# A change to a kernel

A Trainium2 kernel in raw Bass. Each change is traced through the code before it is run; then its result is given, and at the end why.

## The inputs

From the reference program:

~~~python
kernel_name = 'mk_adj_resnorm_d4_adj_r2_0249e4'
~~~

The reference program's inputs, by name, type and shape:

~~~text
x: float32 [8, 1024, 128]
adj: float32 [1024, 1024]
L0_gnn_weight: float32 [128, 128]
L0_gnn_bias: float32 [128]
L1_gnn_q: float32 [128, 128]
L1_gnn_k: float32 [128, 128]
L1_gnn_v: float32 [128, 128]
L2_gnn_g_w: float32 [257]
L2_gnn_g_b: float32 []
L2_gnn_weight: float32 [128, 128]
L2_gnn_bias: float32 [128]
L3_gnn_weight: float32 [3, 1, 128, 128]
L3_gnn_bias: float32 [1, 1, 128]
~~~

## The kernel

This version passes the check below. Parts that the changes do not touch are left out, as marked.

~~~python
import concourse.bass as bass
from concourse import mybir
from contextlib import ExitStack
import numpy as np
F32 = mybir.dt.float32
F16 = mybir.dt.float16
U32 = mybir.dt.uint32
ALU = mybir.AluOpType
ACT = mybir.ActivationFunctionType
AX = mybir.AxisListType
B, N, D = 8, 1024, 128
P = 128
C = N // P
HALF = 512
# ... lines 15 to 24 left out
ADJ_UP = 256.0
LO_UP = 2048.0
P_UP = 16.0
Y0_DOWN = 1.0 / 1024
Y2_DOWN = 1.0 / 1024
TANH_CAP = 8.0
ROOT, ARG, SHIFT = 5, 6, 7
# ... lines 32 to 35 left out
END = 4
# ... lines 37 to 39 left out
RING = 4
AHEAD = 3
class Count:
    def __init__(self, eng, sem, b, per):
        self.eng, self.sem, self.base, self.per, self.n = eng, sem, b * per, per, 0
# ... lines 45 to 47 left out
    def wait(self):
        self.eng.wait_ge(self.sem, self.base + self.n)
# ... lines 50 to 52 left out
    def end(self):
        assert self.n == self.per, (self.n, self.per)
# ... lines 55 to 57 left out
def adj_resnorm(nc, x, adj, adj_t, w_first, w2, w3, rows, out):
    ctx = ExitStack()
    with ctx:
        def sb(name, shape, dt=F32):
            return ctx.enter_context(nc.sbuf_tensor(name, shape, dt))
        def ps(name, shape):
            return ctx.enter_context(nc.psum_tensor(name, shape, F32))
        def sem(name):
            return ctx.enter_context(nc.semaphore(name))
# ... lines 67 to 72 stand in the diff
        w2_sb = sb("w2_sb", [P, D])
        w0s, ms, vs, w2s = (sb(n_, [P, 2, D], F16) for n_ in ("w0s", "ms", "vs", "w2s"))
        w3s = sb("w3s", [P, 3, 2, D], F16)
        wjp = sb("wjp", [P, 4])
        bias = sb("bias", [P, 5 * D + 2])
        b0_bc, b2_bc, b3_bc, wj_bc, wi_bc = (bias[:, j * D:(j + 1) * D] for j in range(5))
# ... lines 79 to 85 stand in the diff
        xmax, xpow, xinv, c_y0 = (sb(n_, [P, 1]) for n_ in ("xmax", "xpow", "xinv", "c_y0"))
        x0s = sb("x0s", [P, 2, C, D], F16)
        yT = sb("yT", [P, 2, N], F16)
        x1T = sb("x1T", [P, 2, N], F16)
        xts = (x1T, sb("x1Tb", [P, 2, N], F16))
        gs = (sb("g", [P, 2, N], F16), sb("gb_", [P, 2, N], F16))
        rs = sb("rs", [P, 2, N], F16)
        vhis = (sb("vhi", [P, C, AVW], F16), sb("vhib", [P, C, AVW], F16))
        vhss = (sb("vhs", [P, C, AVW], F16), sb("vhsb", [P, C, AVW], F16))
        vlos = (sb("vlo", [P, C, D], F16), sb("vlob", [P, C, D], F16))
        att = sb("att", [P, RING, N])
        p_hi, p_lo = sb("p_hi", [P, RING, N], F16), sb("p_lo", [P, RING, N], F16)
        xas = (sb("xa", [P, C, D]), sb("xb1", [P, C, D]))
        qT, kT, w0_sb, v_sb, m_sb = (xas[1][:, j] for j in range(5))
        x2s = sb("x2s", [P, 2, C, D], F16)
        one_sj = sb("one_sj", [P, C, 3], F16)
# ... lines 102 to 109 left out
        xq = sb("xq", [P, 2, N], F16)
# ... lines 111 to 118 left out
        junk = att[:].rearrange("p r n -> p (r n)").bitcast(F16)
        row_bufs = [t[:].rearrange("p c d -> p (c d)") for t in (pq, u, tmp)]
        row_bufs.append(x2s[:].rearrange("p a c d -> p (a c d)").bitcast(F32))
        r0 = ps("r0", [P, N])
        r1 = ps("r1", [P, N])
        av = ps("av", [P, 3, HALF])
        m7 = ps("m7", [P, HALF])
        r2 = av[:].rearrange("p a n -> p (a n)")[:, 0:N]
        def cd(ap):
            return ap.rearrange("p (c d) -> p c d", c=C)
# ... lines 129 to 135 stand in the diff
                 "xx_mm xb_c xb_ok y2_mm y2_hi y2_lo rr_mm p2_mm l2_c x3t_mm x3t_hi x3t_lo "
                 "r_mm r_hi r_lo p_mm p_cp u_mm u_ok t_mm q_ok q_hi q_lo o_mm fa f_c stored").split()
        names += [f"ln{k_}{end}" for k_ in range(4) for end in ("", "_r", "_v", "_a")]
        S = {n_: sem(n_) for n_ in names}
# ... lines 140 to 142 left out
        def half(h):
            return slice(h * HALF, (h + 1) * HALF)
        def chunk(c):
            return slice(c * P, (c + 1) * P)
        def half_chunks(h):
            return slice(h * C // 2, (h + 1) * C // 2)
# ... lines 149 to 152 left out
        def y2_src(b, h):
            if is_first(b, B - 1):
                return r1[:, half(h)]
            return r0[:, half(1)] if is_first(b, B - 2) and h == 1 else m7[:]
# ... lines 157 to 159 left out
        def _(sp):
            sp.dma_start(x0[:], x[0]).then_inc(S["x_in"], 16)
            for c in range(C):
                sp.dma_start(adjT[:, c, :], adj_t[chunk(c)]).then_inc(adj_in[c], 16)
                if c == 0:
                    sp.dma_start(xas[1][:, 0:4], w_first).then_inc(S["wq_in"], 16)
            sp.dma_start(x0_of(1)[:], x[1]).then_inc(S["x1_in"], 16)
            sp.dma_start(bias[:], rows.partition_broadcast(P)).then_inc(S["bc_in"], 16)
            for c in range(C):
# ... lines 169 to 171 left out
                if c >= len(row_bufs):
                    sp.wait_ge(S["deg_ok"], c - len(row_bufs) + 1)
                sp.dma_start(row_bufs[c % len(row_bufs)], adj[chunk(c)]).then_inc(row_in[c], 16)
# ... lines 175 to 185 left out
            for h, (first, end) in enumerate(END_PARTS):
                sp.wait_ge(S["ln3_v"], h + 1)
                sp.wait_ge(S["ln3_a"], B + h)
                sp.dma_start(out_v[B - 1][:, first:end], z_end.outb[:, first:end]).then_inc(S["stored"], 16)
            sp.wait_ge(S["stored"], 16 * (B + 1))
        @block.gpsimd
        def _(pool):
# ... lines 193 to 208 left out
            pool.wait_ge(S["deg_ok"], C)
# ... lines 210 to 227 left out
            for h, part in enumerate(END_PARTS):
                hc = slice(*part)
# ... lines 230 to 233 left out
        def _(act):
            def copy(dst, src, scale=1.0, **more):
                return nc.scalar.activation(dst, src, ACT.Copy, scale=scale, **more)
            def x0_hi(b):
                act.wait_ge(S["x_st"], 5 * (b + 1))
                copy(x0s[:, 0], x0_of(b)[:], xinv[:]).then_inc(S["x_hi"], 1)
            for c in range(C):
                act.wait_ge(adj_in[c], 16)
                if c < C - 1:
                    copy(a_hi[:, c], adjT[:, c], ADJ_UP).then_inc(S["adj_hi"], 1)
                else:
                    for h in range(2):
                        copy(a_hi[:, c, half(h)], adjT[:, c, half(h)], ADJ_UP).then_inc(S["adj_hi"], 1)
                if c == 0:
                    x0_hi(0)
# ... lines 249 to 254 stand in the diff
                    copy(junk[:, c * N:(c + 1) * N], row_bufs[c % len(row_bufs)], accum_out=deg[:, c:c + 1]).then_inc(S["deg_ok"], 1)
            def bias_rows():
                act.wait_ge(S["bc_in"], 16)
                act.wait_ge(S["sc_ok"], 1)
                for c in range(C):
                    l_ = copy(b3_rows[:, c], b3_bc[:], root_deg[:, c:c + 1])
                l_.then_inc(S["b3_ok"], 1)
            def norm(k_, b, t, first, end=C):
                act.wait_ge(S[f"ln{k_}"], LN_LINKS[k_] * (b + 1))
                for j in range(first, end):
                    l_ = nc.scalar.activation(t[:, j], t[:, j], ACT.Identity, scale=small[:, k_, ROOT, j:j + 1],
                                              bias=small[:, k_, SHIFT, j:j + 1])
                if end == C:
                    l_.then_inc(S[f"ln{k_}_a"], 1)
            def copy_x2(b):
# ... lines 270 to 273 left out
                copy(x2s[:, 0], xas[b % 2][:], X_UP).then_inc(S["x2_hi"], 1)
            def y2_hi(b, h):
                act.wait_ge(S["y2_mm"], 2 * b + h + 1)
                copy(yT[:, 0, half(h)], y2_src(b, h), Y2_DOWN).then_inc(S["y2_hi"], 1)
            def x3t_hi(z, b, h):
                act.wait_ge(S["x3t_mm"], 2 * b + h + 1)
                copy(z.xq[:, 0, half(h)], z.acc[:, half(h)], X_UP).then_inc(S["x3t_hi"], 1)
            def r_hi(z, b, h):
                act.wait_ge(S["r_mm"], 2 * b + h + 1)
                for j in range(h * C // 2, (h + 1) * C // 2):
                    l_ = copy(z.gr[:, 0, chunk(j)], r2[:, chunk(j)], r_scale[:, j:j + 1])
                l_.then_inc(S["r_hi"], 1)
            def p_copy(z, b):
                act.wait_ge(S["p_mm"], b + 1)
                copy(z.pq[:], cd(z.acc[:]), R_DOWN * Q_DOWN).then_inc(S["p_cp"], 1)
            def q_hi(z, b, h):
# ... lines 290 to 292 left out
                for j in range(h * C // 2, (h + 1) * C // 2):
                    l_ = copy(z.xq[:, 0, chunk(j)], z.pq[:, j], q_scale[:, j:j + 1])
                l_.then_inc(S["q_hi"], 1)
            def y0_hi(b, h, src):
                act.wait_ge(S["y0_mm"], 2 * b + h + 1)
                copy(yT[:, 0, half(h)], src, Y0_DOWN).then_inc(S["y0_hi"], 1)
            def x1t_hi(b, src):
                for h in range(2):
                    act.wait_ge(S["x1t_mm"], 2 * b + h + 1)
                    copy(xts[b % 2][:, 0, half(h)], src[:, half(h)], X_UP).then_inc(S["x1t_hi"], 1)
            def g_hi(b, src):
                for h in range(2):
                    act.wait_ge(S["g_mm"], 2 * b + h + 1)
                    copy(gs[b % 2][:, 0, half(h)], src[:, half(h)], W_DOWN).then_inc(S["g_hi"], 1)
            def v_hi(b, src):
                for h in range(2):
                    act.wait_ge(S["v_mm"], 2 * b + h + 1)
                    copy(vhis[b % 2][:, half_chunks(h), 0:D], cd(src[:])[:, half_chunks(h)], W_DOWN).then_inc(S["v_hi"], 1)
            def v_scaled(b):
                act.wait_ge(S["v_hi"], 2 * (b + 1))
                copy(vhss[b % 2][:, :, 0:D], vhis[b % 2][:, :, 0:D], 1.0 / LO_UP).then_inc(S["v_s"], 1)
            def exponent(i, t):
                t8, s = i * C, t % RING
                act.wait_ge(S["s_mm"], t8 + t + 1)
                if t8 + t >= RING:
                    act.wait_ge(S["pl"], t8 + t - RING + 1)
# ... lines 319 to 325 stand in the diff
                if t8 + t >= RING:
                    act.wait_ge(S["av_mm"], t8 + t - RING + 1)
                copy(p_hi[:, s], att[:, s], 1.0 / LO_UP).then_inc(S["ph"], 1)
            def row_squares(b, h):
                act.wait_ge(S["e0_c"], row_links(b) + 2 + h)
                for j in range(h * C // 2, (h + 1) * C // 2):
# ... lines 332 to 355 stand in the diff
                p_hi_part(0, C - 1)
                x1t_hi(1, r0)
                g_hi(1, r1)
                v_hi(1, r0)
                v_scaled(1)
                for t in range(C):
                    exponent(1, t)
                    if t >= 1:
                        p_hi_part(1, t - 1)
# ... lines 365 to 372 stand in the diff
            def front(i):
                for t in range(C):
# ... lines 375 to 378 left out
                        act.wait_ge(S["p0_mm"], 2 * (i + 1))
                        y2_hi(i - 1, 0)
# ... lines 381 to 386 stand in the diff
                act.wait_ge(S["p2_mm"], i)
                y0_hi(i + 1, 0, r1[:, half(0)])
                norm(2, i - 1, x3, V_CHUNKS)
                if last:
# ... lines 391 to 394 left out
                y0_hi(i + 1, 1, r1[:, half(1)])
                r_hi(z_all, i - 1, 0)
                if last:
# ... lines 398 to 402 left out
                norm(1, i, xas[i % 2], V_CHUNKS)
                q_hi(z_all, i - 1, 0)
                if last:
# ... lines 406 to 408 left out
                norm(0, i + 1, xas[(i + 1) % 2], V_CHUNKS)
                x1t_hi(i + 1, r1)
                g_hi(i + 1, r2)
                v_hi(i + 1, r1)
                v_scaled(i + 1)
# ... lines 414 to 419 left out
            xa = xas[(B - 1) % 2]
            def last_norm(h):
                act.wait_ge(S["ln1"], LN_LINKS[1] * (B - 1) + 2 * LN_ARG[1] + 1 + h)
                for j in range(h * C // 2 + C // 4, (h + 1) * C // 2):
                    l_ = nc.scalar.activation(xa[:, j], xa[:, j], ACT.Identity, scale=small[:, 1, ROOT, j:j + 1],
                                              bias=small[:, 1, SHIFT, j:j + 1])
                l_.then_inc(S["ln1_a"], 1)
            def last_x2(h):
                act.wait_ge(S["ln1_v"], B + h)
                act.wait_ge(S["ln1_a"], B + h)
                copy(x2s[:, 0, half_chunks(h)], xa[:, half_chunks(h)], X_UP).then_inc(S["x2_hi"], 1)
# ... lines 431 to 459 left out
            for h, (first, end) in enumerate(END_PARTS):
                act.wait_ge(S["ln3"], LN_LINKS[3] * (B - 1) + 2 * LN_ARG[3] + 1 + h)
                for j in range((first + end) // 2, end):
                    l_ = nc.scalar.activation(z_end.outb[:, j], z_end.outb[:, j], ACT.Identity,
                                              scale=small[:, END, ROOT, j:j + 1], bias=small[:, END, SHIFT, j:j + 1])
                l_.then_inc(S["ln3_a"], 1)
        @block.vector
        def _(dve):
# ... lines 468 to 478 left out
            def ln_arg(k_, b, cs=slice(0, C), at=None, before=0):
                ch = Count(dve, S[f"ln{k_}"], b, LN_ARG[k_])
                ch.base, ch.n = LN_LINKS[k_] * b + before, 1
                ch.wait()
                at = k_ if at is None else at
                st, sm = stats[:, at, cs], small[:, at, :, cs]
# ... lines 485 to 500 left out
                ch.end()
            def shift(sm):
                return stt(sm[:, SHIFT], sm[:, 4], 0.5, sm[:, ROOT], ALU.mult, ALU.mult)
            def ln_begin(k_, b, src):
                ln_stats(k_, b, src)
                ln_arg(k_, b)
# ... lines 507 to 509 left out
            def ln_norm(k_, b, t):
                dve.wait_ge(S[f"ln{k_}"], LN_LINKS[k_] * (b + 1))
                sm = small[:, k_]
                for j in range(V_CHUNKS):
                    l_ = ts(t[:, j], t[:, j], sm[:, ROOT, j:j + 1], sm[:, SHIFT, j:j + 1], ALU.mult, ALU.add)
# ... lines 515 to 521 stand in the diff
                if b == 1:
                    dve.wait_ge(S["x1_in"], 16)
                else:
                    dve.wait_ge(S["x_in"], 16 * max(b, 1))
                nc.vector.tensor_reduce(xmax[:], x0_of(b)[:].rearrange("p c d -> p (c d)"), AX.X, ALU.max,
                                        apply_absolute_value=True).then_inc(S["x_max"], 1)
            def x0_scale_read(b):
                dve.wait_ge(S["x_sum"], b + 1)
                ts(xpow[:], m7[:, 4:5], MIN_MAX, None, ALU.max).then_inc(S["x_st"], 1)
            def x0_scales(b):
# ... lines 532 to 538 left out
                ch.end()
            def x0_lo(b):
                dve.wait_ge(S["x_hi"], b + 1)
                stt(x0s[:, 1], x0_of(b)[:], xinv[:], x0s[:, 0], ALU.mult, ALU.subtract).then_inc(S["x_lo"], 1)
            dve.wait_ge(S["ident_ok"], 3)
            ts(ident_up[:], ident[:], ADJ_UP, None, ALU.mult).then_inc(S["iu_ok"], 1)
            x0_max(0)
            x0_scale_read(0)
            x0_scales(0)
            w_ch = Count(dve, S["w_red"], 0, 20)
            def weights_max(first, weights):
                for j, w in enumerate(weights, first):
                    nc.vector.tensor_reduce(wmax[:, j:j + 1], w, AX.X, ALU.max,
                                            apply_absolute_value=True).then_inc(S["w_max"], 1)
            def first_max():
# ... lines 554 to 560 stand in the diff
                nc.vector.tensor_copy(w3c[:, 0], w3_sb[:, 2])
# ... lines 562 to 567 stand in the diff
                dve.wait_ge(S["w_sum"], part + 1)
                w_ch.link(ts(wpow[:, cs], m7[:, 3 * P:3 * P + n_], MIN_MAX, None, ALU.max))
                w_ch.link(ts(wpow[:, cs].bitcast(U32), wpow[:, cs].bitcast(U32), POW2_MASK, None, ALU.bitwise_and))
                w_ch.link(nc.vector.reciprocal(winv[:, cs], wpow[:, cs]))
                w_ch.link(ts(winv[:, cs], winv[:, cs], SUM_UP, None, ALU.mult))
            xw = X_UP * SUM_UP
            def first_coefs():
                ts(c_w0, wpow[:, 0:1], 1.0 / (ADJ_UP * Y0_DOWN * SUM_UP), None, ALU.mult)
                ts(c_tanh, wpow[:, 1:2], 1.0 / (X_UP * xw * W_DOWN * float(np.sqrt(float(D))) * TANH_CAP), None, ALU.mult)
                ts(c_v, wpow[:, 2:3], 1.0 / (xw * W_DOWN), None, ALU.mult)
            def second_coefs():
                ts(c_u, wpow[:, 4:5], 1.0 / xw, None, ALU.mult)
                ts(c_o, wpow[:, 4:5], 1.0 / (xw * R_DOWN * Q_DOWN * ADJ_UP), None, ALU.mult)
            def weights_split(*which):
                parts = ((w0_sb, w0s[:, 0], w0s[:, 1]), (m_sb, ms[:, 0], ms[:, 1]),
                         (v_sb, vs[:, 0], vs[:, 1]), (w2_sb[:], w2s[:, 0], w2s[:, 1]),
                         (w3c, w3s[:, :, 0], w3s[:, :, 1]))
                for j in which:
                    w, hi, lo = parts[j]
                    w_ch.link(ts(hi, w, winv[:, j:j + 1], None, ALU.mult))
                    w_ch.mark(stt(lo, w, winv[:, j:j + 1], hi, ALU.mult, ALU.subtract))
            def gate_weights():
# ... lines 590 to 597 left out
                ch.end()
                w_ch.link(ts(c_l2, wpow[:, 3:4], 1.0 / (X_UP * SUM_UP * ADJ_UP * Y2_DOWN), None, ALU.mult))
                w_ch.mark(ts(c_l2, c_l2, wr_gb[:, 0:1], None, ALU.mult))
            for c in range(C):
                parts = [slice(0, N)] if c < C - 1 else [half(0), half(1)]
                for n_, part in enumerate(parts):
                    dve.wait_ge(S["adj_hi"], c + 1 + n_)
                    stt(a_lo[:, c, part], adjT[:, c, part], ADJ_UP, a_hi[:, c, part], ALU.mult,
                        ALU.subtract).then_inc(S["adj_lo"], 1)
# ... lines 607 to 610 left out
                if c == 4:
                    weights_scale(0, slice(0, 3))
                    first_coefs()
                    weights_split(0)
            def row_scales():
                dve.wait_ge(S["dis_ok"], 1)
                tt(dis2[:], dis[:], dis[:], ALU.mult)
                stt(r_scale[:], dis[:], -R_DOWN, dis[:], ALU.mult, ALU.mult)
                stt(q_scale[:], dis[:], -1.0, dis[:], ALU.mult, ALU.mult)
                ts(eps_deg[:], deg[:], EPS, None, ALU.mult)
                nc.vector.memset(vhis[1][:, :, D:D + 1], 1.0)
                nc.vector.memset(vhss[1][:, :, D:D + 1], 1.0 / LO_UP)
                tt(root_deg[:], deg[:], dis[:], ALU.mult).then_inc(S["sc_ok"], 1)
            def split_lo(dst, src, scale, hi, name, count):
                dve.wait_ge(S[name + "_hi"], count)
                stt(dst, src, scale, hi, ALU.mult, ALU.subtract).then_inc(S[name + "_lo"], 1)
# ... lines 627 to 663 left out
            def u_part(z, b):
                dve.wait_ge(S["u_mm"], b + 1)
                if is_first(b, 0):
                    dve.wait_ge(S["b3_ok"], 1)
                stt(z.u[:], cd(r2), c_u, b3_rows[:], ALU.mult, ALU.add).then_inc(S["u_ok"], 1)
# ... lines 669 to 680 left out
            def end_sum(b, h):
                hc = half_chunks(h)
                dve.wait_ge(S["o_mm"], 2 * b + h + 1)
                stt(u[:, hc], cd(r0[:])[:, hc], c_o, u[:, hc], ALU.mult, ALU.add).then_inc(S["fa"], 1)
# ... lines 685 to 712 left out
            def x2_lo(b):
                dve.wait_ge(S["x2_hi"], b + 1)
                stt(x2s[:, 1], xas[b % 2][:], X_UP, x2s[:, 0], ALU.mult, ALU.subtract).then_inc(S["e1b"], 1)
            def mask(i, t):
                t8, s = i * C, t % RING
                dve.wait_ge(S["ex"], t8 + t + 1)
                tt(att[:, s], att[:, s], adjT[:, t, :], ALU.mult).then_inc(S["pm"], 1)
            def p_lo_part(i, t):
                t8, s = i * C, t % RING
                dve.wait_ge(S["ph"], t8 + t + 1)
                stt(p_lo[:, s], p_hi[:, s], -LO_UP, att[:, s], ALU.mult, ALU.add).then_inc(S["pl"], 1)
            def y0_lo(b, h, src):
                split_lo(yT[:, 1, half(h)], src, Y0_DOWN, yT[:, 0, half(h)], "y0", 2 * b + h + 1)
# ... lines 726 to 735 left out
            class Rows:
                def __init__(self, b):
                    self.b, self.xa = b, xas[b % 2]
                    self.ch = Count(dve, S["e0_c"], 0, row_links(b + 1) - row_links(b))
                    self.ch.base = row_links(b)
                    self.scale = small[:, 4, 2, 0:1]
                def begin(self):
                    self.ch.link(ts(self.scale, c_y0[:], c_w0, None, ALU.mult))
                def y_half(self, h, src):
                    hc = half_chunks(h)
                    dve.wait_ge(S["p0_mm"], 2 * self.b + h + 1)
                    l_ = stt(self.xa[:, hc], cd(src)[:, hc], self.scale, row(b0_bc[:], C // 2), ALU.mult, ALU.add)
                    if self.b < 2:
                        self.ch.link(l_)
                    else:
                        self.ch.mark(l_)
# ... lines 752 to 755 left out
                def arg(self):
# ... lines 757 to 764 left out
                    ch.end()
                def residual(self):
                    dve.wait_ge(S["norm_r"], self.b + 1)
                    for j in range(C):
                        l_ = stt(self.xa[:, j], self.xa[:, j], small[:, 4, ROOT, j:j + 1], x0_of(self.b)[:, j], ALU.mult, ALU.add)
                    l_.then_inc(S["e0"], 1)
                    dve.wait_ge(S["e0"], self.b + 1)
            def start():
                rows = Rows(0)
                rows.begin()
                x0_max(1)
                y0_lo(0, 0, r1[:, half(0)])
                y0_lo(0, 1, r1[:, half(1)])
                dve.wait_ge(S["bc_in"], 16)
                rows.y_half(0, r1[:])
                x0_scale_read(1)
                x0_scales(1)
                rows.stats_half(0)
                rows.y_half(1, r1[:])
# ... lines 784 to 840 stand in the diff
                ln_norm(1, 0, xas[0])
                mask(1, 2)
                p_lo_part(1, 1)
# ... lines 844 to 849 stand in the diff
                    sj_step(sj_ch, 0, k_)
                mask(1, 4)
                p_lo_part(1, 3)
                for k_ in range(2, 4):
# ... lines 854 to 859 stand in the diff
                p_lo_part(1, 6)
                p_lo_part(1, 7)
                y2_lo(0, 0)
                l2_ch = Count(dve, S["l2_c"], 0, L2_LINKS)
                sums_read(0, m7)
                sums(0)
                l2_read(l2_ch, 0, m7)
# ... lines 867 to 872 left out
                    dve.wait_ge(S["stored"], 16 * (i - 2))
                stt(outb[:], u[:], 0.0, x3[:], ALU.max, ALU.add).then_inc(S["f_c"], 1)
# ... lines 875 to 882 stand in the diff
                sums(i - 1)
                mask(i, 0)
                l2_read(l2_ch, i - 1, m7)
                if nxt:
                    x0_scales(i + 1)
                for t in range(1, C):
# ... lines 889 to 895 left out
                    if t == 5 and nxt:
                        y2_lo(i - 1, 0)
                p_lo_part(i, C - 1)
                if nxt:
                    x0_lo(i + 1)
                return l2_ch
            def back(i, l2_ch):
                last = i >= 2
                xa, xn = xas[i % 2], xas[(i + 1) % 2]
                sj_ch = Count(dve, S["sj_c"], i, 5)
                y2_lo(i - 1, 1)
                if last:
# ... lines 908 to 911 left out
                ln_begin(2, i - 1, x3)
                if last:
# ... lines 914 to 919 left out
                y0_lo(i + 1, 0, r1[:, half(0)])
                if last:
# ... lines 922 to 925 left out
                rows = Rows(i + 1)
                rows.begin()
                rows.y_half(0, r1[:])
# ... lines 929 to 932 left out
                y0_lo(i + 1, 1, r1[:, half(1)])
                r_lo(z_all, i - 1, 0)
                rows.y_half(1, r1[:])
# ... lines 936 to 938 left out
                rows.arg()
                ln_shift(1, i)
                ln_norm(1, i, xa)
                q_part(z_all, i - 1, 0)
                rows.residual()
# ... lines 944 to 949 stand in the diff
                for k_ in range(2):
                    sj_step(sj_ch, i, k_)
                x1t_lo(i + 1, r1)
                sj_step(sj_ch, i, 2)
# ... lines 954 to 962 stand in the diff
            front(B - 1)
            xa = xas[(B - 1) % 2]
# ... lines 965 to 995 left out
            ln_begin(2, B - 2, x3)
# ... lines 997 to 1005 left out
            sums_read(B - 1, av[:, 2])
# ... lines 1007 to 1044 left out
            ln_begin(3, B - 2, outb)
            ln_shift(3, B - 2)
            z = z_end
            def end_part(h, first, end):
                hc = slice(first, end)
                dve.wait_ge(S["o_mm"], 2 * B - 1 + h)
                stt(z.u[:, hc], cd((r1[:], r2)[h])[:, hc], c_o, z.u[:, hc], ALU.mult, ALU.add).then_inc(S["fa"], 1)
# ... lines 1052 to 1054 left out
                chunk_stats(END, z.outb, range(first, end)).then_inc(S["ln3"], 1)
                ln_arg(3, B - 1, hc, END, LN_ARG[3] * h)
            def end_norm(h, first, end):
                dve.wait_ge(S["ln3_r"], B + h)
                sm = small[:, END, :, first:end]
# ... lines 1060 to 1062 left out
                for j in range(first, (first + end) // 2):
# ... lines 1064 to 1067 left out
                end_part(h, *part)
            for h, part in enumerate(END_PARTS):
                end_norm(h, *part)
# ... lines 1071 to 1083 stand in the diff
                return mm(dst, s_lo, m_hi, start=False, stop=stop, skip_group_check=True)
            def transpose_half(dst, src, h):
                for j in range(h * C // 2, (h + 1) * C // 2):
                    l_ = nc.tensor.transpose(dst[:, chunk(j)], src[:, j], ident[:])
                return l_
            def project_half(dst, srcT, w_hi, w_lo, h):
                for j in range(h * C // 2, (h + 1) * C // 2):
                    l_ = split_product(dst[:, chunk(j)], srcT[:, 0, chunk(j)], srcT[:, 1, chunk(j)], w_hi, w_lo, True, True)
# ... lines 1092 to 1095 left out
            def apply_laplacian(dst, src, first, last_):
                for j in range(first, last_):
                    for m in range(C):
                        l_ = split_product(dst[:, chunk(j)], a_hi[:, m, chunk(j)], a_lo[:, m, chunk(j)],
                                           src[:, 0, chunk(m)], src[:, 1, chunk(m)], m == 0, m == C - 1)
                return l_
            def laplacian_part(dst, src, h, first, end):
                for j in range(h * C // 2, (h + 1) * C // 2):
                    for m in range(first, end):
# ... lines 1105 to 1115 stand in the diff
                        for part in range(2):
                            mm(dst[:, chunk(m if at is None else m % (C // 2))], x0s[:, part, m], ident_up[:], start=False, stop=False,
# ... lines 1118 to 1123 stand in the diff
                    pe.wait_ge(S["y2_lo"], 2 * b + 1)
                dst = m7[:] if dst is None else dst[:, half(h)]
                for m in range(m0, m0 + 2):
                    l_ = split_product(dst, x2s[:, 0, m], x2s[:, 1, m], a_hi[:, m, half(h)], a_lo[:, m, half(h)],
# ... lines 1128 to 1130 left out
            def sum_x2(dst):
                for j in range(C):
                    mm(dst[:, 0:3], x2s[:, 0, j], one_sj[:, j], start=(j == 0), stop=False, skip_group_check=True)
                    l_ = mm(dst[:, 0:2], x2s[:, 1, j], one_sj[:, j, 0:2], start=False, stop=(j == C - 1),
                            skip_group_check=True)
                l_.then_inc(S["xx_mm"], 1)
            def sums_w2(dst, b):
                pe.wait_ge(S["xb_ok"], b + 1)
                mm(dst[:, 0:P], xb[:, 0], w2_sb[:], start=True, stop=True)
                mm(dst[:, P:2 * P], xb[:, 1], w2_sb[:], start=True, stop=True).then_inc(S["rr_mm"], 1)
            def weights_sum(part, first, end):
# ... lines 1142 to 1150 stand in the diff
                        pe.wait_ge(S["adj_lo"], c + h + 1)
                    l_ = split_product(r1[:, half(h)], x0s[:, 0, c], x0s[:, 1, c], a_hi[:, c, half(h)], a_lo[:, c, half(h)],
                                       c == 0, c == C - 1)
                    if c // (C // 2) == h:
                        for part in range(2):
                            l_ = mm(r1[:, chunk(c)], x0s[:, part, c], ident_up[:], start=False, stop=False, skip_group_check=True)
                    if c == C - 1:
                        l_.then_inc(S["y0_mm"], 1)
            def layer0_half(b, h, dst):
                pe.wait_ge(S["y0_lo"], 2 * b + h + 1)
                project_half(dst, yT, w0s[:, 0], w0s[:, 1], h).then_inc(S["p0_mm"], 1)
            def row_max_sum(b):
                pe.wait_ge(S["x_max"], b + 1)
                mm(m7[:, 4:5], ones[:], xmax[:], start=True, stop=True).then_inc(S["x_sum"], 1)
            def x1_t(b, dst):
                pe.wait_ge(S["ln0_v"], b + 1)
                transpose_half(dst, xas[b % 2], 0).then_inc(S["x1t_mm"], 1)
                pe.wait_ge(S["ln0_a"], b + 1)
                transpose_half(dst, xas[b % 2], 1).then_inc(S["x1t_mm"], 1)
            def g_product(b, dst):
                xt = xts[b % 2]
                for h in range(2):
                    pe.wait_ge(S["x1t_lo"], 2 * b + h + 1)
                    split_product(dst[:, half(h)], ms[:, 0], ms[:, 1], xt[:, 0, half(h)], xt[:, 1, half(h)],
# ... lines 1175 to 1178 left out
            def scores(i, t):
                xt, g = xts[i % 2], gs[i % 2]
                dst = (r1, r0)[(t + (i == 0)) % 2]
                for h in range(2):
                    l_ = split_product(dst[:, half(h)], xt[:, 0, chunk(t)], xt[:, 1, chunk(t)],
                                       g[:, 0, half(h)], g[:, 1, half(h)], True, True)
# ... lines 1185 to 1188 left out
            def attend(i, t):
# ... lines 1190 to 1192 left out
                for j in range(C):
                    o = (j % 3) * AVW
                    acc = av[:, j // 3, o:o + D + 1]
                    mm(acc, p_hi[:, s, chunk(j)], vhi[:, t, 0:D + 1], start=(t == 0 and j % 3 == 0), stop=False,
                       skip_group_check=True)
                    mm(acc[:, 0:D], p_hi[:, s, chunk(j)], vlo[:, t, :], start=False, stop=False, skip_group_check=True)
                    l_ = mm(acc, p_lo[:, s, chunk(j)], vhs[:, t, 0:D + 1], start=False, stop=(t == C - 1),
                            skip_group_check=True)
                l_.then_inc(S["av_mm"], 1)
            def start():
                pe.wait_ge(S["w_red"], 6)
# ... lines 1204 to 1232 stand in the diff
                x1_t(1, r0)
                attend(0, 6)
# ... lines 1235 to 1241 stand in the diff
                pe.wait_ge(S["v_lo"], 4)
                scores(1, 1)
                next_scores(1, 2)
                next_scores(1, 3)
# ... lines 1246 to 1251 stand in the diff
                pe.wait_ge(S["x_st"], 11)
                pe.wait_ge(S["e1b"], 1)
# ... lines 1254 to 1265 left out
                sum_x2(m7)
                sums_w2(m7, 0)
# ... lines 1268 to 1270 left out
            def front(i):
                nxt = i < B - 1
# ... lines 1273 to 1280 left out
                if nxt:
                    pe.wait_ge(S["y2_lo"], 2 * (i - 1))
                    row_max_sum(i + 1)
                pe.wait_ge(S["e1b"], i)
                pe.wait_ge(S["y2_lo"], 2 * (i - 1))
                sum_x2(m7)
                next_scores(i, 2)
                if nxt:
                    pe.wait_ge(S["x_st"], 5 * (i + 1) + 1)
                sums_w2(m7, i - 1)
# ... lines 1291 to 1321 left out
            def back(i):
                pe.wait_ge(S["y2_lo"], 2 * i)
                pe.wait_ge(S["th"], (i + 1) * C)
                project(r0, yT, w2s[:, 0], w2s[:, 1]).then_inc(S["p2_mm"], 1)
# ... lines 1326 to 1330 left out
                transpose_half(r0, x3, 0).then_inc(S["x3t_mm"], 1)
                pe.wait_ge(S["ln2_a"], i)
                transpose_half(r0, x3, 1).then_inc(S["x3t_mm"], 1)
                adj_x0(1, C - 3)
                pe.wait_ge(S["e1a"], i + 1)
                for h in range(2):
                    pe.wait_ge(S["x3t_lo"], 2 * (i - 1) + h + 1)
                    project_half(r2, xq, w3s[:, 0, 0], w3s[:, 0, 1], h).then_inc(S["r_mm"], 1)
                project(r0, xq, w3s[:, 1, 0], w3s[:, 1, 1]).then_inc(S["p_mm"], 1)
# ... lines 1340 to 1345 left out
                project_half(r2, xq, w3s[:, 2, 0], w3s[:, 2, 1], 1).then_inc(S["u_mm"], 1)
                laplacian_part(r0, rs, 0, C // 2, C).then_inc(S["t_mm"], 1)
                apply_laplacian(r0, rs, C // 2, C).then_inc(S["t_mm"], 1)
# ... lines 1349 to 1354 left out
                laplacian_part(r0, xq, 0, C // 2, C).then_inc(S["o_mm"], 1)
# ... lines 1356 to 1358 left out
                laplacian_part(r0, xq, 1, C // 2, C).then_inc(S["o_mm"], 1)
# ... lines 1360 to 1364 left out
            def r_product(z, b):
                for h in range(2):
                    pe.wait_ge(S["x3t_lo"], 2 * b + h + 1)
                    project_half(r2, z.xq, w3s[:, 0, 0], w3s[:, 0, 1], h).then_inc(S["r_mm"], 1)
            def p_product(z):
                project(z.acc, z.xq, w3s[:, 1, 0], w3s[:, 1, 1]).then_inc(S["p_mm"], 1)
            def u_product(z, b):
# ... lines 1372 to 1374 left out
                project_half(r2, z.xq, w3s[:, 2, 0], w3s[:, 2, 1], 1).then_inc(S["u_mm"], 1)
# ... lines 1376 to 1383 left out
            project(r0, yT, w2s[:, 0], w2s[:, 1]).then_inc(S["p2_mm"], 1)
            for first in (0, 2):
                pe.wait_ge(S["e1b"], B + first // 2)
# ... lines 1387 to 1399 left out
            apply_laplacian(r0, rs, 0, C // 2).then_inc(S["t_mm"], 1)
            apply_laplacian(r0, rs, C // 2, C - 1)
            x3_t(z_end, B - 1)
            apply_laplacian(r0, rs, C - 1, C).then_inc(S["t_mm"], 1)
# ... lines 1404 to 1411 left out
            for h in range(2):
                apply_laplacian(r0, xq, h * C // 2, (h + 1) * C // 2).then_inc(S["o_mm"], 1)
            pe.wait_ge(S["q_lo"], 2 * B)
            for h, (first, end) in enumerate(END_PARTS):
                if h == 1:
                    pe.wait_ge(S["u_ok"], B)
                apply_laplacian((r1, r2)[h], z_end.xq, first, end).then_inc(S["o_mm"], 1)
# ... lines 1419 to 1445 left out
~~~

## The check

Each version is built for the chip and then run in the instruction-level simulator with its race detector on. The run must end, and the outputs must be finite and agree with the reference within bounds. A version can fail by a data race, a semaphore race, a deadlock, NaN or inf, wrong values, a read of memory that it has not written, or a refusal by the build. The simulator fills memory that was never written with NaN and refuses most reads of bytes that still belong to an earlier tile. The race detector takes semaphore waits and drains, with what follows from them, as order. Queue order serves between TensorE's matmuls and transposes, except in the row-tile case below; on another engine it does not order a compute instruction's write after an earlier compute instruction's read, whatever the distance. It also counts as data races, when nothing orders them, two engines on one PSUM bank and 32-partition quadrant, reads included; two matmuls from different row tiles of one tiling mode into one bank and quadrant; and two Pool instructions in which different Q7 cores both read or both write the same 16 partitions, the cores being counted from each operand's start partition. A wait on an engine's compute instruction covers its earlier compute instructions. Most reads of SBUF or PSUM bytes last written under another tensor's name are refused, padding included.

## Change 1, to the kernel above

~~~diff
--- before.py
+++ after.py
@@ -67,6 +67,8 @@
         adjT = sb("adjT", [P, C, N])
         a_hi = sb("a_hi", [P, C, N], F16)
         a_lo = sb("a_lo", [P, C, N], F16)
+        d_hi = sb("d_hi", [P, N], F16)
+        d_lo = sb("d_lo", [P, N], F16)
         ident = sb("ident", [P, P])
         ident_up = sb("ident_up", [P, P], F16)
         ones = sb("ones", [P, P])
@@ -79,7 +81,7 @@
         wr_gb = bias[:, 5 * D:5 * D + 2]
         wmax, wpow, winv = (sb(n_, [P, 5]) for n_ in ("wmax", "wpow", "winv"))
         coef = sb("coef", [P, 8])
-        c_w0, c_tanh, c_v, c_l2, c_u, c_o, c_exp = (coef[:, j:j + 1] for j in range(7))
+        c_w0, c_tanh, c_v, c_l2, c_u, c_o = (coef[:, j:j + 1] for j in range(6))
         deg, dis, dis2, root_deg, eps_deg, r_scale, q_scale = (sb(n_, [P, C]) for n_ in ("deg", "dis", "dis2", "root_deg", "eps_deg", "r_scale", "q_scale"))
         b3_rows = sb("b3_rows", [P, C, D])
         x0 = sb("x0", [P, C, D])
@@ -129,7 +131,7 @@
         z_all = Stage(x3, xq, rs, pq, u, outb, r0)
         z_end = Stage(cd(att[:, 0]), x1T, p_hi[:, 0:2], cd(att[:, 1]), cd(att[:, 2]), cd(att[:, 3]), r1)
         names = ("w_in bc_in wq_in iu_ok x_in x1_in ident_ok const_ok m_cp w3_c m_mm w_max w_sum w_red w_ok wj_c "
-                 "adj_hi adj_lo deg_ok sc_ok b3_ok "
+                 "dg_mm dg_hi dg_lo adj_hi adj_lo adj_up deg_ok sc_ok b3_ok "
                  "norm_sq norm_r dis_ok x_max x_sum x_st x_hi x_lo "
                  "y0_mm y0_hi y0_lo p0_mm e0_c e0 x1t_mm x1t_hi x1t_lo g_mm g_hi g_lo v_mm v_hi v_s v_lo "
                  "s_mm th ex pm ph pl av_mm e1a e1a_c x2_hi sj_c e1b "
@@ -249,6 +251,10 @@
                 if c == 1:
                     act.wait_ge(S["m_mm"], 1)
                     copy(m_sb, m7[:, 2 * P:3 * P]).then_inc(S["m_cp"], 1)
+            def scale_adj(first, last_):
+                for c in range(first, last_):
+                    act.wait_ge(S["adj_lo"], c + 1 if c < C - 1 else C + 1)
+                    copy(adjT[:, c], adjT[:, c], LO_UP * P_UP).then_inc(S["adj_up"], 1)
             def degrees(first, last_):
                 for c in range(first, last_):
                     act.wait_ge(row_in[c], 16)
@@ -319,7 +325,7 @@
                 dst = (r1, r0)[(t + (i == 0)) % 2]
                 nc.scalar.activation(att[:, s], dst[:], ACT.Tanh, scale=c_tanh).then_inc(S["th"], 1)
                 act.wait_ge(S["th"], t8 + t + 1)
-                nc.scalar.activation(att[:, s], att[:, s], ACT.Exp, scale=TANH_CAP, bias=c_exp).then_inc(S["ex"], 1)
+                nc.scalar.activation(att[:, s], att[:, s], ACT.Exp, scale=TANH_CAP).then_inc(S["ex"], 1)
             def p_hi_part(i, t):
                 t8, s = i * C, t % RING
                 act.wait_ge(S["pm"], t8 + t + 1)
@@ -332,24 +338,29 @@
                     l_ = nc.scalar.activation(tmp[:, j], xas[b % 2][:, j], ACT.Square, accum_out=small[:, 4, 0, j:j + 1])
                 l_.then_inc(S["norm_sq"], 1)
             def start():
+                scale_adj(0, 3)
                 y0_hi(0, 0, r1[:, half(0)])
                 y0_hi(0, 1, r1[:, half(1)])
+                degrees(0, 3)
                 x0_hi(1)
-                degrees(0, 4)
+                for h in range(2):
+                    act.wait_ge(S["dg_mm"], h + 1)
+                    copy(d_hi[:, half(h)], r0[:, half(h)], 1.0 / ADJ_UP).then_inc(S["dg_hi"], 1)
+                scale_adj(3, C)
+                degrees(3, 6)
                 act.wait_ge(S["p0_mm"], 2)
                 y0_hi(1, 0, m7[:])
-                degrees(4, 6)
                 norm(0, 0, xas[0], V_CHUNKS)
                 x1t_hi(0, r1)
                 degrees(6, 7)
                 g_hi(0, r2)
-                degrees(7, 8)
                 y0_hi(1, 1, av[:, 2])
                 v_hi(0, r1)
-                v_scaled(0)
-                act.wait_ge(S["const_ok"], 1)
                 for t in range(C):
                     exponent(0, t)
+                    if t == 0:
+                        v_scaled(0)
+                        degrees(7, 8)
                     if t >= 1:
                         p_hi_part(0, t - 1)
                 norm(0, 1, xas[1], V_CHUNKS)
@@ -365,8 +376,6 @@
                     if t == 1:
                         norm(1, 0, xas[0], V_CHUNKS)
                         copy_x2(0)
-                    if t == 4:
-                        bias_rows()
                 p_hi_part(1, C - 1)
                 act.wait_ge(S["p0_mm"], 4)
                 y2_hi(0, 0)
@@ -381,6 +390,8 @@
                 p_hi_part(i, C - 1)
             def back(i):
                 last = i >= 2
+                if not last:
+                    bias_rows()
                 act.wait_ge(S["y0_mm"], 2 * (i + 1))
                 x0_hi(i + 1)
                 y2_hi(i - 1, 1)
@@ -515,7 +526,7 @@
                 l_.then_inc(S[f"ln{k_}_v"], 1)
             nc.vector.memset(ones[:], 1.0)
             nc.vector.memset(one_sj[:, :, 0:1], 1.0)
-            nc.vector.memset(c_exp, float(np.log(LO_UP * P_UP)))
+            nc.vector.memset(x1T[:, 0, half(0)], 1.0)
             nc.vector.memset(vhis[0][:, :, D:D + 1], 1.0)
             nc.vector.memset(vhss[0][:, :, D:D + 1], 1.0 / LO_UP).then_inc(S["const_ok"], 1)
             def x0_max(b):
@@ -554,7 +565,7 @@
                 dve.wait_ge(S["wq_in"], 16)
                 dve.wait_ge(S["m_cp"], 1)
                 weights_max(0, (w0_sb, m_sb, v_sb))
-            def second_max():
+            def third_layer_weights():
                 ch = Count(dve, S["w3_c"], 0, 2)
                 dve.wait_ge(S["w_in"], 16 * 2)
                 tt(w3c[:, 2], w3_sb[:, 0], w3_sb[:, 1], ALU.add)
@@ -562,6 +573,7 @@
                 ch.link(stt(w3c[:, 1], w3_sb[:, 2], 4.0, w3_sb[:, 1], ALU.mult, ALU.add))
                 ch.link(tt(w3c[:, 2], w3c[:, 2], w3_sb[:, 2], ALU.add))
                 ch.end()
+            def later_max():
                 weights_max(3, (w2_sb[:], w3c.rearrange("p k d -> p (k d)")))
             def weights_scale(part, cs):
                 n_ = cs.stop - cs.start
@@ -784,57 +796,58 @@
                 rows.stats_half(1)
                 rows.arg()
                 x0_lo(1)
+                for h in range(2):
+                    split_lo(d_lo[:, half(h)], r0[:, half(h)], 1.0 / ADJ_UP, d_hi[:, half(h)], "dg", h + 1)
+                third_layer_weights()
                 rows.residual()
                 ln_begin(0, 0, xas[0])
                 weights_split(1, 2)
-                y0_lo(1, 0, m7[:])
+                later_max()
                 ln_shift(0, 0)
                 ln_norm(0, 0, xas[0])
+                y0_lo(1, 0, m7[:])
                 x1t_lo(0, r1)
                 g_lo(0, r2)
                 y0_lo(1, 1, av[:, 2])
                 v_lo(0, r1)
                 rows = Rows(1)
                 rows.begin()
+                rows.y_half(0, r2)
+                rows.y_half(1, r2)
+                dve.wait_ge(S["adj_up"], C)
                 mask(0, 0)
+                weights_scale(1, slice(3, 5))
+                second_coefs()
                 for t in range(1, C):
                     mask(0, t)
                     p_lo_part(0, t - 1)
                     if t == 1:
-                        rows.y_half(0, r2)
-                        rows.y_half(1, r2)
-                    if t == 2:
                         rows.stats_half(0)
                         rows.stats_half(1)
                         rows.arg()
+                    if t == 2:
+                        row_scales()
                     if t == 3:
-                        row_scales()
-                        second_max()
+                        rows.residual()
                     if t == 4:
-                        rows.residual()
+                        ln_begin(0, 1, xas[1])
                     if t == 5:
-                        ln_begin(0, 1, xas[1])
-                    if t == 6:
                         ln_shift(0, 1)
                         ln_norm(0, 1, xas[1])
-                        weights_scale(1, slice(3, 5))
-                        second_coefs()
+                    if t == 6:
                         gate_weights()
                 p_lo_part(0, C - 1)
                 x1t_lo(1, r0)
-                weights_split(3, 4)
-                w_ch.end()
-                x0_max(2)
                 g_lo(1, r1)
                 v_lo(1, r0)
                 row_sums(0)
                 for j in range(C):
                     l_ = attention_residual(0, j)
                 l_.then_inc(S["e1a"], 1)
-                x0_scale_read(2)
                 mask(1, 0)
                 dve.wait_ge(S["e1a"], 1)
                 ln_begin(1, 0, xas[0])
+                x0_max(2)
                 mask(1, 1)
                 p_lo_part(1, 0)
                 ln_shift(1, 0)
@@ -844,6 +857,7 @@
                 x2_lo(0)
                 mask(1, 3)
                 p_lo_part(1, 2)
+                x0_scale_read(2)
                 x0_scales(2)
                 sj_ch = Count(dve, S["sj_c"], 0, 5)
                 for k_ in range(2):
@@ -854,6 +868,8 @@
                     sj_step(sj_ch, 0, k_)
                 mask(1, 5)
                 p_lo_part(1, 4)
+                weights_split(3, 4)
+                w_ch.end()
                 mask(1, 6)
                 p_lo_part(1, 5)
                 mask(1, 7)
@@ -875,8 +891,6 @@
             def front(i):
                 nxt = i < B - 1
                 l2_ch = Count(dve, S["l2_c"], i - 1, L2_LINKS)
-                if nxt:
-                    x0_max(i + 1)
                 sums_read(i - 1, m7)
                 if nxt:
                     x0_scale_read(i + 1)
@@ -944,6 +958,7 @@
                 q_lo(z_all, i - 1, 0)
                 ln_begin(0, i + 1, xn)
                 q_part(z_all, i - 1, 1)
+                x2_lo(i)
                 ln_shift(0, i + 1)
                 ln_norm(0, i + 1, xn)
                 q_lo(z_all, i - 1, 1)
@@ -954,9 +969,10 @@
                 end_sum(i - 1, 0)
                 g_lo(i + 1, r2)
                 v_lo(i + 1, r1)
+                if i + 2 < B:
+                    x0_max(i + 2)
                 end_sum(i - 1, 1)
                 sj_step(sj_ch, i, 3)
-                x2_lo(i)
             back(1, start())
             for i in range(2, B - 1):
                 back(i, front(i))
@@ -1071,13 +1087,20 @@
         @block.tensor
         def _(pe):
             mm = nc.tensor.matmul
+            def keep_busy(n):
+                for _ in range(n):
+                    mm(r0[:, half(0)], ident_up[:], x1T[:, 0, half(0)], start=True, stop=True)
+            pe.wait_ge(S["const_ok"], 1)
+            pe.wait_ge(S["iu_ok"], 1)
+            keep_busy(9)
             pe.wait_ge(S["x_max"], 1)
-            pe.wait_ge(S["const_ok"], 1)
             mm(m7[:, 4:5], ones[:], xmax[:], start=True, stop=True).then_inc(S["x_sum"], 1)
+            keep_busy(2)
             pe.wait_ge(S["wq_in"], 16)
             pe.wait_ge(S["x_st"], 1)
             mm(m7[:, 2 * P:3 * P], qT, kT, start=True, stop=True).then_inc(S["m_mm"], 1)
             pe.wait_ge(S["ident_ok"], 3)
+            keep_busy(11)
             def split_product(dst, s_hi, s_lo, m_hi, m_lo, start, stop):
                 mm(dst, s_hi, m_hi, start=start, stop=False, skip_group_check=True)
                 mm(dst, s_hi, m_lo, start=False, stop=False, skip_group_check=True)
@@ -1105,11 +1128,21 @@
                         l_ = split_product(dst[:, chunk(j)], a_hi[:, m, chunk(j)], a_lo[:, m, chunk(j)],
                                            src[:, 0, chunk(m)], src[:, 1, chunk(m)], m == 0 and j == h * C // 2, m == C - 1)
                 return l_
-            def adj_x0(h, first=0, last_=C, dst=r1, at=None):
+            def adj_x0(h, first=0, last_=C, dst=r1, at=None, loops=True):
                 own = [m for m in range(C) if m // (C // 2) == h]
                 order = own + [m for m in range(C) if m not in own]
+                base = h * HALF
                 for n_ in range(first, last_):
                     m = order[n_]
+                    if m in own and loops:
+                        ends = (base, m * P, (m + 1) * P, base + HALF)
+                        pieces = [(a, e) for a, e in zip(ends, ends[1:]) if a < e]
+                        for x_part, hi, lo in ((0, a_hi, d_hi), (0, a_lo, d_lo), (1, a_hi, d_hi)):
+                            for a, e in pieces:
+                                src = lo[:, a:e] if a == m * P else hi[:, m, a:e]
+                                l_ = mm(dst[:, a:e], x0s[:, x_part, m], src, start=(n_ == 0 and x_part == 0 and hi is a_hi and a == base),
+                                        stop=False, skip_group_check=True)
+                        continue
                     l_ = split_product(dst[:, half(h if at is None else at)], x0s[:, 0, m], x0s[:, 1, m], a_hi[:, m, half(h)],
                                        a_lo[:, m, half(h)], n_ == 0, n_ == C - 1)
                     if m in own:
@@ -1118,6 +1151,14 @@
                                skip_group_check=True)
                 if last_ == C:
                     l_.then_inc(S["y0_mm"], 1)
+            def loop_blocks():
+                for h in range(2):
+                    for m in range(h * C // 2, (h + 1) * C // 2):
+                        dst = r0[:, chunk(m)]
+                        mm(dst, ident_up[:], a_hi[:, m, chunk(m)], start=True, stop=False, skip_group_check=True)
+                        mm(dst, ident_up[:], a_lo[:, m, chunk(m)], start=False, stop=False, skip_group_check=True)
+                        l_ = mm(dst, ident_up[:], ident_up[:], start=False, stop=True, skip_group_check=True)
+                    l_.then_inc(S["dg_mm"], 1)
             def adj_x2_part(b, part, dst=None):
                 h, m0 = part // 4, 2 * (part % 4)
                 if part == 4 and dst is None:
@@ -1142,9 +1183,8 @@
                 pe.wait_ge(S["w_max"], end)
                 mm(m7[:, 3 * P:3 * P + end - first], ones[:], wmax[:, first:end], start=True, stop=True).then_inc(S["w_sum"], 1)
             pe.wait_ge(S["x_lo"], 1)
-            pe.wait_ge(S["iu_ok"], 1)
             for c in range(C):
-                if c == 4:
+                if c == 3:
                     weights_sum(0, 0, 3)
                 for h in range(2):
                     if h == 0 or c == C - 1:
@@ -1204,29 +1244,30 @@
                 layer0_half(0, 0, r1)
                 row_max_sum(1)
                 layer0_half(0, 1, r1)
+                loop_blocks()
+                keep_busy(10)
                 pe.wait_ge(S["x_lo"], 2)
-                adj_x0(0, 0, C, m7, 0)
-                adj_x0(1, 0, 4, av[:, 2], 0)
+                adj_x0(0, 0, C, m7, 0, False)
+                adj_x0(1, 0, 4, av[:, 2], 0, False)
                 x1_t(0, r1)
-                adj_x0(1, 4, 6, av[:, 2], 0)
+                adj_x0(1, 4, 6, av[:, 2], 0, False)
                 pe.wait_ge(S["w_red"], 10)
                 g_product(0, r2)
-                adj_x0(1, 6, C, av[:, 2], 0)
+                adj_x0(1, 6, C, av[:, 2], 0, False)
                 v_product(0, r1)
                 pe.wait_ge(S["g_lo"], 2)
                 scores(0, 0)
+                layer0_half(1, 0, r2)
+                layer0_half(1, 1, r2)
+                weights_sum(1, 3, 5)
                 pe.wait_ge(S["v_lo"], 2)
                 scores(0, 1)
-                layer0_half(1, 0, r2)
-                layer0_half(1, 1, r2)
                 next_scores(0, 2)
                 next_scores(0, 3)
                 pe.wait_ge(S["e0_c"], 8 + 3)
                 attend(0, 0)
                 for t in range(4, C):
                     next_scores(0, t)
-                    if t == C - 1:
-                        weights_sum(1, 3, 5)
                     attend(0, t - 3)
                 attend(0, 5)
                 pe.wait_ge(S["th"], C - 1)
@@ -1235,7 +1276,6 @@
                 pe.wait_ge(S["th"], C)
                 g_product(1, r1)
                 attend(0, 7)
-                row_max_sum(2)
                 v_product(1, r0)
                 pe.wait_ge(S["g_lo"], 4)
                 scores(1, 0)
@@ -1246,6 +1286,7 @@
                 pe.wait_ge(S["e1a"], 1)
                 attend(1, 0)
                 next_scores(1, 4)
+                row_max_sum(2)
                 attend(1, 1)
                 next_scores(1, 5)
                 attend(1, 2)
~~~

### Trace

1. The diff, hunk by hunk.
 - SBUF: `d_hi`, `d_lo` added, [P,N] F16, 2 KiB each per partition. `c_exp` is dropped.
 - Semaphores: `dg_mm dg_hi dg_lo adj_up` added.
 - ACT: `scale_adj` multiplies `adjT` in place. `Exp` loses its bias. In `start`, `scale_adj`, `degrees` and `v_scaled` are rearranged, a copy of `r0` into `d_hi` is added, and the `const_ok` wait is removed. `bias_rows` moves to `back`.
 - DVE: `x1T[:, 0, half(0)]` is set to 1.0 in place of `c_exp`. `second_max` is split in two. In `start`, `d_lo` is made from `r0`, a wait on `adj_up` is added, and the weights and rows work is reordered. `x0_max`, `x0_scale_read(2)` and `x2_lo` move.
 - PE: `keep_busy` writes `r0[:, half(0)]`, called with 9, 2, 11 and 10. `adj_x0` gets a `loops` form that reads `d_hi`/`d_lo`. `loop_blocks` writes `r0`. `weights_sum`, `layer0_half(1, ·)` and `row_max_sum(2)` move.

2. Is the factor lost with `c_exp` put back, and once only? Old: bias log(2048·16). New: `copy(adjT[:, c], adjT[:, c], LO_UP * P_UP)`, then `tt(att[:, s], att[:, s], adjT[:, t, :], ALU.mult)`. The same product 32768·exp·adj results. `scale_adj` runs over 0..2 and 3..7, so each chunk is scaled once.

3. Can the in-place scaling overtake a reader of the unscaled `adjT`? The readers are the `a_hi` copy on ACT and the `a_lo` op on DVE. For c = 0, `scale_adj` waits `adj_lo` >= 1, and for c = 6 it waits 7. For c = 7 it waits C+1 = 9, which covers both halves. The `a_lo` op itself waited `adj_hi`, so the ACT read is covered through it. `mask(0, 0)` follows `dve.wait_ge(S["adj_up"], C)`, that is 8, so all masks see the scaled values. This place closes.

4. Does the removed `act.wait_ge(S["const_ok"], 1)` leave something unordered? On ACT it guarded `c_exp`, which is gone. `v_scaled` reads only columns 0:D, which `v_hi` wrote and which are waited by `v_hi` >= 2. The column D memsets are read by PE, and PE waits `const_ok` at its top. Closed.

5. First `keep_busy(9)`: operands are `ident_up` (waited by `iu_ok`) and `x1T[:, 0, half(0)]`. The memset stands before the instruction that increments `const_ok` on the same queue, and a wait on an engine's compute instruction covers its earlier compute instructions. Both operands are F16, the output is 512 fp32 columns, one bank. ACT overwrites this `x1T` half in `x1t_hi(0, r1)` only after `x1t_mm`, which PE raises after these matmuls. The calls with 9, 2 and 11 come before any printed reader of `r0`. These close.

6. Now the call with 10. PE `start` prints these lines one after another:
 `layer0_half(0, 1, r1)`
 `loop_blocks()`
 `keep_busy(10)`
 `pe.wait_ge(S["x_lo"], 2)`
 `loop_blocks` for h = 0 runs m = 0..3 into `r0[:, 0:512]`, three matmuls each, and the last one raises `dg_mm` to 1. For h = 1, m = 4..7 into columns 512:1024, `dg_mm` = 2. `r0` is [P, 1024] fp32, two banks: half 0 is one bank, half 1 the other.

7. Who reads half 0? ACT: `act.wait_ge(S["dg_mm"], h + 1)`, then `copy(d_hi[:, half(h)], r0[:, half(h)], 1.0 / ADJ_UP)`. For h = 0 it needs `dg_mm` >= 1 and reads columns 0:512. DVE: `split_lo(d_lo[:, half(h)], r0[:, half(h)], ..., "dg", h + 1)` waits `dg_hi` >= 1 and reads the same columns. Both reads lie after the raise that PE makes before `keep_busy`.

8. Does anything hold the ten matmuls back until those reads are done? `keep_busy` has no wait in its body: `mm(r0[:, half(0)], ident_up[:], x1T[:, 0, half(0)], start=True, stop=True)`. Between `loop_blocks()` and this call no wait is printed, and the hunk is contiguous there. The earlier waits of PE, such as `y0_lo` inside `layer0_half(0, 1, r1)`, concern work that precedes `dg_mm`. They cannot imply `dg_hi` >= 1 or `dg_lo` >= 1, because those increments depend on `dg_mm`, raised later. The `x_lo` wait comes after the ten matmuls, and in DVE order `x0_lo(1)` even precedes the `d_lo` ops, so it would not cover them either.

9. So PE writes columns 0:512 of `r0` while ACT, then DVE, read the same bytes, with no order in the direction read-before-write. The Trainium skill's PSUM page says that a TensorE write and a ScalarE or VectorE read of one bank and quadrant at once raise a collision, and that these must be guarded by a semaphore. It also says that a matmul with the first-of-group flag overwrites the data. The check counts both the shared bytes and the bank as data races. Is an order given by time? The detector takes only semaphores and drains, so the length of a schedule does not help.

10. What would the values be? If the ten matmuls land first, half 0 holds ident_up·1 = 256 in every column, so half 0 of `d_hi` would be 1.0 everywhere, and the diagonal blocks for h = 0 of later `adj_x0` calls would be wrong. That is a consequence of the same fault.

11. Could something stop the run earlier? The order of waits: PE `weights_sum(1, 3, 5)` needs `w_max` = 5, raised by `later_max` before `y0_lo(1, 0, m7[:])`; `weights_scale(1, ...)` then finds `w_sum` = 2. It writes `m7` after `layer0_half(1, ·)`, whose `y0_lo` waits cover the readers of `m7`. `row_max_sum(2)` follows `attend(1, 0)` and `next_scores(1, 4)`, while DVE meets `x0_scale_read(2)` after `p_lo_part(1, 2)`; `attend(1, 0)` needs only parts issued before that. `bias_rows` in `back(1)` stands ahead of the `u_part` wait on `b3_ok`. No cycle appears.

12. Legality: the pieces of `adj_x0`, for m = 1 in h = 0, are (0,128), (128,256), (256,512), all inside one bank, with F16 operands. Growth is 4 KiB of SBUF, and the total cannot be formed since declarations are left out.

13. Forecast: the certain fault is the unguarded `keep_busy(10)` over half 0 of `r0` against the `d_hi` copy and the `d_lo` op. It is present on every schedule as an unordered pair, and it comes early in the run, before any output could be compared. A data race is expected first, with wrong values behind it.

Verdict before the run: it fails with a data race (chance of passing: 3 in 100).

### Result

The version failed with a data race.

~~~text
PsumBankConflict: PSUM bank conflict (core 0): Activation READ(r0) and the earlier PE WRITE(r0) both use PSUM bank 0, partitions 0-31, and nothing orders them: the earlier instruction is PE instruction #148 and engine Activation is only synchronized with PE instructions through #126.
Prior Instruction I-4016 :  PE Matmult out=[dt.float32@r0_set:[[1024, 128], [1, 512]]] in=[dt.float16@x1T_set:[[2048, 128], [1, 512]], dt.float16@ident_up_set:[[128, 128], [1, 128]]] start_tensor_calc=True stop_tensor_calc=True tile_size=(128, 128) tile_position=(0, 0) 
Current Instruction I-248 : ACT Activation wait:S[dg_mm]>=1 out=[dt.float16@d_hi_set:[[1024, 128], [1, 512]]] in=[dt.float32@r0_set:[[1024, 128], [1, 512]], 0, 0.00390625, 0] func=ActivationFunctionType.Copy  update:S[dg_hi]++1
~~~

## Trying a fix

Steps 6 to 9 found this fault. PE #148, the `x1T` by `ident_up` matmul of `keep_busy(10)`, writes `r0` bank 0 while ACT's `d_hi` copy knows PE only through #126, its `dg_mm` >= 1. The filler needs a bank nobody reads: `r2` half 0, first filled by `g_product(0, r2)`. A `dg_lo` wait would outlast `x_lo` >= 2.

~~~diff
--- before.py
+++ after.py
@@ -1090,5 +1090,5 @@
             def keep_busy(n):
                 for _ in range(n):
-                    mm(r0[:, half(0)], ident_up[:], x1T[:, 0, half(0)], start=True, stop=True)
+                    mm(r2[:, half(0)], ident_up[:], x1T[:, 0, half(0)], start=True, stop=True)
             pe.wait_ge(S["const_ok"], 1)
             pe.wait_ge(S["iu_ok"], 1)
~~~

All fillers then write the first bank of `av`. Its first printed product, `g_product(0, r2)`, comes later on the same queue, and its readers wait for `g_mm`, so `r0` half 0 keeps the loop blocks until `d_hi` and `d_lo` are made. No semaphore count or space changes. What remains is a use of `r2` in left-out start lines, or a second fault in the moved `x2_lo`, `bias_rows` or `row_max_sum`, whose surroundings are only partly printed. Chance of passing: 84 in 100.

The patched version passed the check.

The run confirms that the filler in `r2` lets the check pass, and with it the change's other hunks together, though none was tested alone; the patched version was not run on a chip. The patch cures the fault and adds no wait. All 32 filler matmuls remain, and the last ten may still run beside the `d_hi` and `d_lo` work. That nothing else used this bank early rested partly on left-out lines.

## Why change 1 failed

The check's own rule decides the case: two engines on one PSUM bank and quadrant need an order, reads included. Before the change no `d_hi` or `d_lo` read of `r0` existed, and the first printed write of `r0` in PE's `start` was `scores(0, 0)`, behind `g_lo` >= 2.

A chip would be exposed too (not run): the Trainium skill's PSUM page says colliding accesses raise an error and can return wrong data.

The trace in hindsight. Steps 7 and 8 decided it, and they hold: the reads wait for `dg_mm` and what follows from it, and nothing holds `keep_busy(10)` back.

Step 11 rested partly on left-out lines: the waits inside `attend` and `next_scores` are not printed, so "No cycle appears" was not fully shown there. The patched version, which differs from the failing one in a single line, settles that doubt for the simulator, along with the space sum left open in step 12.

To carry over. When filler matmuls are added to keep TensorE busy, check who still reads the PSUM bank they write at each call: a semaphore raised by an earlier matmul lets the reader start but does not hold back the matmuls that follow it.
